# A change to a kernel

A Trainium2 kernel in raw Bass. Each change is traced through the code before it is run; then its result is given, and at the end why.

## The inputs

From the reference program:

~~~python
kernel_name = 'mk_audio_tower_d4_tok_audfeat256_r4_ff6eda'
~~~

The reference program's inputs, by name, type and shape:

~~~text
x: float32 [4, 750, 64]
L0_tok_w_real: float32 [64, 64, 16]
L0_tok_w_imag: float32 [64, 64, 16]
L0_tok_phases: float32 [16]
L0_attn_f_in_w: float32 [256, 64]
L0_attn_f_conv_w: float32 [128, 4]
L0_attn_f_conv_b: float32 [128]
L0_attn_f_xproj_w: float32 [36, 128]
L0_attn_f_dt_w: float32 [128, 4]
L0_attn_f_dt_b: float32 [128]
L0_attn_f_A_log: float32 [128, 16]
L0_attn_f_D: float32 [128]
L0_attn_f_out_w: float32 [64, 128]
L0_attn_b_in_w: float32 [256, 64]
L0_attn_b_conv_w: float32 [128, 4]
L0_attn_b_conv_b: float32 [128]
L0_attn_b_xproj_w: float32 [36, 128]
L0_attn_b_dt_w: float32 [128, 4]
L0_attn_b_dt_b: float32 [128]
L0_attn_b_A_log: float32 [128, 16]
L0_attn_b_D: float32 [128]
L0_attn_b_out_w: float32 [64, 128]
L0_ffn_Wq_pk: float32 [64, 512]
L0_ffn_pk_keys: float32 [2, 64, 8, 32]
L0_ffn_Wq: float32 [64, 512]
L0_ffn_keys_table: float32 [32768, 64]
L0_ffn_values_table: float32 [32768, 64]
L0_ffn_Wo: float32 [512, 64]
L1_attn_A: float32 [64]
L1_attn_B: float32 [64, 64]
L1_attn_C: float32 [64, 64]
L1_attn_h0: float32 [64]
L1_ffn_gamma: float32 [64]
L1_ffn_beta: float32 [64]
L1_ffn_Wr: float32 [64, 8]
L1_ffn_br: float32 [8]
L1_ffn_W1: float32 [8, 64, 128]
L1_ffn_b1: float32 [8, 128]
L1_ffn_W2: float32 [8, 128, 64]
L1_ffn_b2: float32 [8, 64]
L2_attn_wq: float32 [1024, 64]
L2_attn_wkv: float32 [128, 64]
L2_attn_wo: float32 [64, 1024]
L2_attn_q_norm_w: float32 [64]
L2_attn_k_norm_w: float32 [64]
L2_ffn_gate_w: float32 [64, 8]
L2_ffn_gate_b: float32 [8]
L2_ffn_w1: float32 [8, 64, 256]
L2_ffn_b1: float32 [8, 256]
L2_ffn_w2: float32 [8, 256, 64]
L2_ffn_b2: float32 [8, 64]
L3_attn_Wqk: float32 [128, 64]
L3_attn_Wv: float32 [64, 64]
L3_attn_Wpos: float32 [8, 3]
L3_attn_bpos: float32 [8]
L3_attn_Wproj: float32 [64, 64]
L3_attn_bproj: float32 [64]
L3_attn_gating: float32 [8]
L3_ffn_gate_w: float32 [64, 8]
L3_ffn_gate_b: float32 [8]
L3_ffn_W1: float32 [8, 64, 128]
L3_ffn_b1: float32 [8, 128]
L3_ffn_W2: float32 [8, 128, 64]
L3_ffn_b2: float32 [8, 64]
~~~

## The kernel

This version passes the check below. Parts that the changes do not touch are left out, as marked.

~~~python
import numpy as np
import concourse.bass as bass
from concourse import mybir
from concourse.alu_op_type import AluOpType as ALU
ACT = mybir.ActivationFunctionType
AX = mybir.AxisListType
F32 = mybir.dt.float32
BF16 = mybir.dt.bfloat16
U32 = mybir.dt.uint32
I32 = mybir.dt.int32
P = 128
B = 4
S_IN = 750
TAPS = 16
T = S_IN - TAPS + 1
NT = -(-T // P)
TP = NT * P
TAIL = T - (NT - 1) * P
TW = 736
D = 64
XC = TP + TAPS + 1
# ... lines 22 to 24 left out
DI, DS, DTR, DC = 128, 16, 4, 4
PH, NK, DK, TOPK = 8, 64, 32, 16
NKV = NK * NK
ROW = [TOPK // (a + 1) for a in range(TOPK)]
START = [sum(ROW[:a]) for a in range(TOPK)]
NCAND = sum(ROW)
GROUPS = [(a, ROW.count(ROW[a]), ROW[a]) for a in range(TOPK) if a == 0 or ROW[a] != ROW[a - 1]]
E = 8
CAP = -(-5 * B * T // (4 * E))
# ... lines 34 to 45 stand in the diff
    w |= {"pk_wq": (D, PH * D), "pk_wo": (P, 4 * D)}
    w |= {"ssm_A": (D, 1), "ssm_h0": (D, 1), "ssm_B": (D, D), "ssm_C": (D, D)}
    w |= {"gamma": (P, D), "beta": (P, D)}
    for m, f in (("m1", 128), ("m2", 256), ("m3", 128)):
        w |= {m + "_g": (D + 1, E), m + "_w1": (D, E * f), m + "_b1": (P, E * f // P), m + "_w2": (P, E * f // P * D),
# ... lines 51 to 57 stand in the diff
    return {"cv_r": (P, TAPS // 2 * D), "cv_i": (P, TAPS // 2 * D), "cv_ph": (P, TAPS // 2),
            "pk_q": (DK, 2 * PH * D), "pk_k": (DK, 2 * PH * NK)}
def columns(layout):
    at, place = 0, {}
    for name, (rows, cols) in layout.items():
        place[name] = (rows, at, cols)
        at += cols
    return place, at
class Core:
    def __init__(self, nc):
# ... lines 68 to 70 left out
        self.ps = nc.alloc_psum_tensor("psum", [P, 8, 512], F32)
        self.kept = {}
        self.last = None
        def sb(name, shape, dt=F32):
            return nc.alloc_sbuf_tensor(name, shape, dt)
# ... lines 76 to 88 left out
        self.yT = sb("normed_T", [D + 1, TP])
# ... lines 90 to 93 left out
        self.arena = sb("arena", [P, ARENA])
        self.at = 0
        self.kv = sb("gathered", [P, NT, 2, PH * D])
        self.poso = self.kv[:, :, :, :].rearrange("p t s n -> p (t s n)")[:, 0:B * NT * D].rearrange(
            "p (b t d) -> p b t d", b=B, t=NT)
        self.pv = sb("product_values", [P, NT, PH * D])
        n = NT * PH * TOPK
        self.idx, self.idx_next = sb("rows", [P, n], I32), sb("rows_next", [P, 2, n], I32)
        self.wgt, self.wgt_next = sb("row_weights", [P, n]), sb("row_weights_next", [P, 2, n])
        self.fetch = Fetch(self)
    def W(self, name):
        rows, at, cols = self.place[name]
        return self.w[0:rows, at:at + cols]
    def take(self, cols, rows=P, dt=F32):
        at = self.at
        self.at += cols
        assert self.at <= ARENA, (self.at, ARENA)
        v = self.arena[0:rows, at:at + cols]
        return v if dt == F32 else v.bitcast(dt)
    def free(self, at=0):
        self.at = at
    def sems(self, stage, names):
        if stage not in self.kept:
            self.kept[stage] = [self.nc.alloc_semaphore(f"{stage}_{n}") for n in names]
        return self.kept[stage]
# ... lines 119 to 125 left out
HALF = TOPK // 2
SLOTS = 4
LEAD = 2
class Fetch:
    def __init__(self, c):
        self.c = c
        self.rows = [c.nc.alloc_sbuf_tensor(f"fetched_{s}", [P, HALF, 2 * D], F32) for s in range(SLOTS)]
        self.part = c.nc.alloc_sbuf_tensor("fetched_sum", [P, 2 * D], F32)
        self.landed = [c.nc.alloc_semaphore(f"rows_landed_{s}") for s in range(SLOTS)]
        self.used, self.chain = c.nc.alloc_semaphore("rows_used"), c.nc.alloc_semaphore("rows_chain")
# ... lines 136 to 142 left out
    def limit(self):
        return min(self.total, self.eaten + LEAD) * HALF if self.active else 0
    def issue(self, pool, upto, most=1 << 30):
        c = self.c
        while self.active and self.started < upto and most:
            f, k = divmod(self.started, HALF)
            s = f % SLOTS
            if f >= SLOTS and k == 0:
                pool.wait_ge(self.used, f - SLOTS + 1)
            n = f // 2 * TOPK + f % 2 * HALF + k
            pool.indirect_dma_start(self.rows[s][:, k, :], None, self.table,
                                    bass.IndirectOffsetOnAxis(ap=c.idx[:, n:n + 1], axis=0)).then_inc(self.landed[s], 16)
            self.started += 1
            most -= 1
# ... lines 157 to 163 left out
    def link(self, dve, ins):
        self.links += 1
        ins.then_inc(self.chain, 1)
        dve.wait_ge(self.chain, self.links)
    def eat(self, dve):
# ... lines 169 to 177 left out
        nc.vector.tensor_reduce(part if f % 2 else o, rs, AX.X, ALU.add).then_inc(self.used, 1)
# ... lines 179 to 182 left out
    def finish(self):
# ... lines 184 to 186 left out
            def _(dve):
                while self.eaten < self.total:
                    self.eat(dve)
            @block.gpsimd
            def _(pool):
                c.clear(pool, c.last)
                self.issue(pool, self.total * HALF)
                for s in range(SLOTS):
                    pool.wait_ge(self.landed[s], 16 * HALF * (self.total // SLOTS))
        with c.nc.Block() as block:
            @block.gpsimd
            def _(pool):
                pool.dma_reset(range(self.landed[0].num, self.landed[-1].num + 1))
                pool.sem_clear(range(self.landed[0].num, self.chain.num + 1))
        c.last = None
        self.active = False
def linker(eng, sem, start=0):
    n = [start]
    def link(ins):
        n[0] += 1
        ins.then_inc(sem, 1)
        eng.wait_ge(sem, n[0])
    return link
def bc(ap, shape, axis):
    return ap.unsqueeze(axis).to_broadcast(shape)
def setup(c, weights, raw):
# ... lines 213 to 216 left out
    def R(name):
        rows, at, cols = place[name]
# ... lines 219 to 221 left out
    loaded, chain, trig, folded, anz, gz = c.sems("setup", ["loaded", "chain", "trig", "folded", "A", "gate"])
    with nc.Block() as block:
        @block.sync
        def _(sp):
            sp.dma_start(rw[:, :], raw).then_inc(loaded, 16)
            sp.dma_start(c.w[:, :], weights).then_inc(loaded, 16)
        @block.scalar
        def _(act):
            act.wait_ge(loaded, 32)
            for k, d in enumerate("fb"):
                act.activation(c.An[:, k, :], c.W(d + "_alog"), ACT.Exp).then_inc(anz, 1)
            act.activation(c.sg[:, :], c.W("ga_g"), ACT.Sigmoid).then_inc(gz, 1)
            act.wait_ge(trig, 1)
            act.activation(tr[2], tr[0], ACT.Sin, scale=TWO_PI).then_inc(trig, 1)
            act.activation(tr[3], tr[1], ACT.Sin, scale=TWO_PI).then_inc(trig, 1)
# ... lines 237 to 248 left out
            link(nc.vector.tensor_copy(c.bselb[:, :], c.W("bsel")))
# ... lines 250 to 268 left out
        def _(pe):
            pe.wait_ge(loaded, 32)
            for n in range(2 * PH):
                last = pe.matmul(c.ps[0:D, n // PH, n % PH * NK:(n % PH + 1) * NK], R("pk_q")[:, n * D:(n + 1) * D],
                                 R("pk_k")[:, n * NK:(n + 1) * NK], start=True, stop=True)
            last.then_inc(folded, 1)
    c.last = "setup"
TWO_PI = 6.283185307179586
ROUND = 12582912.0
def conv(c, x, b):
# ... lines 279 to 281 left out
    loaded, made = c.sems("conv", ["loaded", "made"])
    with nc.Block() as block:
        @block.sync
        def _(sp):
            sp.dma_start(xT[:, 0:XC - 1], x[bass.ds(b * P, P), :]).then_inc(loaded, 16)
        @block.tensor
        def _(pe):
            pe.wait_ge(loaded, 16)
            for i in range(NT):
                for m in range(TAPS // 2):
                    last = pe.matmul(c.ps[:, 0, i * D:(i + 1) * D], xT[:, i * P + 2 * m:(i + 1) * P + 2 * m],
                                     c.convw[:, m, :], start=(m == 0), stop=(m == TAPS // 2 - 1))
            last.then_inc(made, 1)
        @block.vector
        def _(dve):
            c.fetch.hook(dve, 8)
            c.fetch.hook(dve, 8)
            dve.wait_ge(made, 1)
            nc.vector.tensor_copy(c.h[:, :, :].rearrange("p t d -> p (t d)"), c.ps[:, 0, 0:NT * D])
        @block.gpsimd
        def _(pool):
            c.clear(pool, c.last)
            c.fetch.issue(pool, c.fetch.limit())
    c.last = "conv"
def norm(c, src, affine=None, stage="ln"):
    nc = c.nc
    chain, var, root, normed, turned = c.sems(stage, ["chain", "var", "root", "normed", "turned"])
# ... lines 309 to 311 left out
    with nc.Block() as block:
        @block.vector
        def _(dve):
# ... lines 315 to 320 left out
            nc.vector.tensor_scalar(v, s, 1.0 / D, LN_EPS, ALU.mult, ALU.add).then_inc(var, 1)
            dve.wait_ge(root, 1)
            link(nc.vector.reciprocal(r, std))
            if affine:
                link(nc.vector.tensor_tensor(c.y[:, :, :], c.y[:, :, :], bc(r, full, 2), ALU.mult))
                link(nc.vector.tensor_tensor(c.y[:, :, :], c.y[:, :, :], bc(affine[0], full, 1), ALU.mult))
                nc.vector.tensor_tensor(c.y[:, :, :], c.y[:, :, :], bc(affine[1], full, 1), ALU.add).then_inc(normed, 1)
# ... lines 328 to 331 left out
        def _(pe):
            pe.wait_ge(normed, 1)
            for i in range(NT):
                last = pe.transpose(c.ps[0:D, i // 4, i % 4 * P:(i % 4 + 1) * P], c.y[:, i, :], c.W("ident"))
                if i in (3, NT - 1):
                    last.then_inc(turned, 1)
        @block.scalar
        def _(act):
            act.wait_ge(var, 1)
            nc.scalar.activation(std, v, ACT.Sqrt).then_inc(root, 1)
            for k, (lo, hi) in enumerate(((0, 4), (4, NT))):
                act.wait_ge(turned, k + 1)
                nc.scalar.activation(c.yT[0:D, lo * P:hi * P], c.ps[0:D, k, 0:(hi - lo) * P], ACT.Copy)
        @block.gpsimd
        def _(pool):
            c.clear(pool, c.last)
            c.fetch.issue(pool, c.fetch.limit())
    c.last = stage
def mamba(c):
# ... lines 351 to 354 left out
    xc, sz, dt, dtx = (c.take(TW) for _ in range(4))
    bcb = c.take(TW // 2, 96, BF16)
    dA = [c.take(TW) for _ in range(2)]
    dBu = [c.take(TW) for _ in range(2)]
# ... lines 359 to 365 left out
    (chain, padded, projected, evacuated, convolved, activated, low, lowcopied, dtproj, soft, dtready,
     split, bready, cready, decay, inp, state, outp, summed, gated, aready, prod) = c.sems("mamba", [
# ... lines 368 to 370 left out
    def two(bank, rows=P):
        return c.ps[0:rows, bank:bank + 2, 0:H]
    def halves(v, rows=P):
        return v.rearrange("p (s n) -> p s n", s=2)
    sums = []
    with nc.Block() as block:
        @block.tensor
        def _(pe):
            for k, d in enumerate("fb"):
                if k:
                    pe.wait_ge(outp, DS)
# ... lines 382 to 414 left out
            pe.wait_ge(outp, 2 * DS)
# ... lines 416 to 421 left out
        def _(act):
            for k, d in enumerate("fb"):
# ... lines 424 to 427 left out
                nc.scalar.activation(halves(xin[:, DC - 1:]), two(0), ACT.Copy).then_inc(evacuated, 1)
                act.wait_ge(projected, 2 * k + 2)
                nc.scalar.activation(halves(sz), two(2), ACT.Silu).then_inc(activated, 1)
                act.wait_ge(convolved, 3 * k + 3)
                nc.scalar.activation(xc, v, ACT.Silu, bias=c.W(d + "_cb")).then_inc(activated, 1)
                act.wait_ge(low, k + 1)
                nc.scalar.activation(halves(dlow), two(4, DTR), ACT.Copy).then_inc(lowcopied, 1)
                act.wait_ge(dtproj, k + 1)
                nc.scalar.activation(halves(ea), two(0), ACT.Abs, bias=c.W(d + "_dtb")).then_inc(aready, 1)
                nc.scalar.activation(halves(eb), two(0), ACT.Relu, bias=c.W(d + "_dtb")).then_inc(soft, 1)
                act.wait_ge(aready, 3 * k + 1)
                nc.scalar.activation(ec, ea, ACT.Exp, scale=-1.0).then_inc(aready, 1)
                act.wait_ge(aready, 3 * k + 2)
                nc.scalar.activation(ed, ec, ACT.Ln, bias=1.0).then_inc(aready, 1)
                act.wait_ge(dtready, k + 1)
                for n in range(DS):
# ... lines 444 to 446 left out
                    nc.scalar.activation(dA[g % 2], dt, ACT.Exp, scale=c.An[:, k, n:n + 1]).then_inc(decay, 1)
        @block.vector
        def _(dve):
            link = linker(dve, chain)
            for k, d in enumerate("fb"):
# ... lines 452 to 459 left out
                for j in range(DC - 1):
                    nc.vector.scalar_tensor_tensor(out=v, in0=xin[:, j:j + TW], scalar=cw[:, j:j + 1], in1=v,
                                                   op0=ALU.mult, op1=ALU.add).then_inc(convolved, 1)
                    dve.wait_ge(convolved, 3 * k + j + 1)
                dve.wait_ge(low, k + 1)
                if k:
                    dve.wait_ge(cready, DS)
                link(nc.vector.tensor_copy(halves(bcb[0:32, :]), two(6, 32)))
                link(nc.vector.tensor_tensor(halves(r1), two(6, 32), halves(bcb[0:32, :]), ALU.subtract))
                link(nc.vector.tensor_copy(mid, r1))
                link(nc.vector.tensor_tensor(r2, r1, mid, ALU.subtract))
                link(nc.vector.tensor_copy(bcb[32:64, :], mid))
                nc.vector.tensor_copy(bcb[64:96, :], r2).then_inc(split, 1)
                dve.wait_ge(aready, 3 * k + 3)
                dve.wait_ge(soft, k + 1)
# ... lines 475 to 488 stand in the diff
                        dve.wait_ge(summed, (g - 2) // DS * (DS + 1) + (g - 2) % DS + 2)
                    nc.vector.tensor_tensor(halves(hc[g % 2]), halves(hs[g % 2]), two(o + 2), ALU.mult).then_inc(outp, 1)
                    sums.append((c.fetch.eaten * HALF, c.fetch.limit()))
                    c.fetch.hook(dve, 1.7)
            dve.wait_ge(prod, 1)
            hf = c.h[:, :, :].rearrange("p t d -> p (t d)")
            link(nc.vector.tensor_tensor(hf, hf, c.ps[:, 0, 0:NT * D], ALU.add))
            link(nc.vector.tensor_tensor(c.h[:, :, :], c.h[:, :, :], c.y[:, :, :], ALU.add))
        @block.gpsimd
        def _(pool):
            c.clear(pool, c.last)
            nc.gpsimd.memset(xin[:, 0:DC - 1], 0.0).then_inc(padded, 1)
            for k in range(2):
                nc.gpsimd.memset(yd[k][:, TW:TP], 0.0).then_inc(padded, 1)
            for k, d in enumerate("fb"):
# ... lines 504 to 506 left out
                for n in range(DS):
# ... lines 508 to 510 left out
                    pool.wait_ge(summed, k * (DS + 1) + n + 1)
                    nc.gpsimd.tensor_tensor(yacc, yacc, hc[g % 2], ALU.add).then_inc(summed, 1)
                    c.fetch.issue(pool, sums[g][1], most=2)
                pool.wait_ge(summed, (k + 1) * (DS + 1))
                nc.gpsimd.tensor_tensor(yd[k][:, 0:TW], yacc, sz, ALU.mult).then_inc(gated, 1)
            c.fetch.issue(pool, c.fetch.limit())
    c.last = "mamba"
def topk(c, b):
# ... lines 519 to 522 left out
    rest = c.take(2 * PH * NK).rearrange("p (s h k) -> p s h k", s=2, h=PH)
# ... lines 524 to 530 left out
    pos = c.take(PH * TOPK, dt=U32).rearrange("p (h k) -> p h k", h=PH)
# ... lines 532 to 536 left out
    chain, scored, copied, taken, shift, expd = c.sems("topk", ["chain", "scored", "copied", "taken", "shift", "exp"])
    def largest(dve, link, lists):
        for src, _, top, _ in lists:
# ... lines 540 to 542 left out
        for src, left, top, _ in lists:
# ... lines 544 to 546 left out
        for _, left, top, _ in lists:
# ... lines 548 to 555 left out
    with nc.Block() as block:
        @block.tensor
        def _(pe):
            for i in range(NT):
                if i >= 2:
                    pe.wait_ge(copied, i - 1)
                for s in range(2):
                    last = pe.matmul(c.ps[:, i % 2 * 2 + s, :], c.yT[0:D, i * P:(i + 1) * P],
                                     c.fold[:, s, :, :].rearrange("p h k -> p (h k)"), start=True, stop=True)
                last.then_inc(scored, 1)
        @block.scalar
        def _(act):
            for i in range(NT):
                act.wait_ge(scored, i + 1)
                if i >= 2:
                    act.wait_ge(taken, i - 1)
                nc.scalar.activation(sim[i % 2].rearrange("p (s n) -> p s n", s=2),
                                     c.ps[:, i % 2 * 2:i % 2 * 2 + 2, :], ACT.Copy).then_inc(copied, 1)
# ... lines 574 to 579 left out
        def _(dve):
            link = linker(dve, chain)
            nc.vector.tensor_copy(c.hall[:, one(b), :], c.h[:, :, :].rearrange("p t d -> p (t d)").unsqueeze(1))
            for i in range(NT):
                dve.wait_ge(copied, i + 1)
# ... lines 585 to 603 left out
                nc.vector.tensor_tensor(shifted, best, best[:, :, 0:1].to_broadcast([P, PH, TOPK]),
                                        ALU.subtract).then_inc(shift, 1)
# ... lines 606 to 623 left out
        def _(pool):
            c.clear(pool, c.last)
            c.fetch.issue(pool, c.fetch.limit())
    c.last = "topk"
def pk_project(c, kv, q, kT):
    nc = c.nc
    made, copied = c.sems("pkp", ["made", "copied"])
    n_units = 2 * (PH // 2) + 2 * (PH // 2)
    with nc.Block() as block:
        @block.tensor
        def _(pe):
            u = 0
            for hp in range(PH // 2):
                for s in range(2):
                    if u >= 4:
                        pe.wait_ge(copied, u - 3)
                    pe.matmul(c.ps[:, u % 4, 0:TP // 2], c.W("pk_wq")[:, hp * P:(hp + 1) * P],
                              c.yT[0:D, s * TP // 2:(s + 1) * TP // 2], start=True, stop=True).then_inc(made, 1)
                    u += 1
            for hp in range(PH // 2):
                for s in range(2):
                    pe.wait_ge(copied, u - 3)
# ... lines 646 to 648 left out
                    last.then_inc(made, 1)
                    u += 1
        @block.scalar
        def _(act):
            for u in range(n_units):
                act.wait_ge(made, u + 1)
                hp, s = u % 8 // 2, u % 2
                dst = (q[:, s * NT // 2:(s + 1) * NT // 2, hp, :] if u < 8 else
                       kT[:, hp, s * TP // 2:(s + 1) * TP // 2].rearrange("p (t n) -> p t n", n=P))
                nc.scalar.activation(dst, c.ps[:, u % 4, 0:TP // 2].rearrange("p (t n) -> p t n", n=P), ACT.Copy,
                                     scale=(float(D) ** -0.5 if u < 8 else 1.0)).then_inc(copied, 1)
        @block.vector
        def _(dve):
            nc.vector.tensor_copy(c.pv[:, :, :], c.kv[:, :, 1, :])
        @block.gpsimd
        def _(pool):
            c.clear(pool, c.last)
            c.fetch.issue(pool, c.fetch.limit())
    c.last = "pkp"
def attention(c, heads, span, q, k, v, dv, out, masks=None, rowscale=None, finish=None, pos=None):
    nc = c.nc
    at = c.at
    wide = max(min(span(j)[1] * P, T) - span(j)[0] * P for j in range(NT))
    wide = -(-wide // P) * P
    units = [(j, h) for j in range(NT) for h in range(heads)]
# ... lines 674 to 678 left out
    lin = [c.take(wide) for _ in range(2)] if pos else None
# ... lines 680 to 682 left out
    chain, scored, biased, expd, tready, copy_a, copy_v, summed, normed, linear, lift, back = c.sems(
# ... lines 684 to 691 left out
    def cols(j):
        t0, t1 = span(j)
        return min(t1 * P, T) - t0 * P
# ... lines 695 to 706 left out
    def rows(t):
        return min(P, T - t * P)
    with nc.Block() as block:
        @block.tensor
        def _(pe):
            def scores(u):
# ... lines 713 to 727 left out
                last.then_inc(scored, 1)
# ... lines 729 to 770 left out
        def copy(eng, n):
# ... lines 772 to 775 left out
            parts = [(a, b, P)] if rows(b - 1) == P else [(a, b - 1, P), (b - 1, b, rows(b - 1))]
            ins = None
            for x, y, r in parts:
# ... lines 779 to 781 left out
                if n % 2 == 0:
                    ins = nc.scalar.activation(dst, src, ACT.Copy)
                else:
                    ins = nc.vector.tensor_copy(dst, src)
            ins.then_inc((copy_a, copy_v)[n % 2], 1)
        @block.scalar
        def _(act):
            def lift_sums(j):
                act.wait_ge(summed, of[(j + 1) * heads - 1][-1] + 1)
# ... lines 791 to 803 stand in the diff
                nc.scalar.activation(probs[u % 2][:, 0:w], sc[u % 2][:, 0:w] if pos else S(u, w), ACT.Exp,
                                     bias=nb[:, u:u + 1], scale=rowscale(h, j) if rowscale else 1.0,
                                     accum_out=zs[:, u:u + 1]).then_inc(expd, 1)
                if u:
                    for n in of[u - 1]:
                        if n % 2 == 0:
# ... lines 810 to 817 left out
        def _(dve):
# ... lines 819 to 829 left out
            for u, (j, h) in enumerate(units):
                w = cols(j)
                if pos:
                    dve.wait_ge(linear, u + 1)
                    if u >= 2:
                        dve.wait_ge(expd, u - 1)
                    nc.vector.scalar_tensor_tensor(out=sc[u % 2][:, 0:w], in0=pos.dist2(j), scalar=pos.w2(h),
                                                   in1=lin[u % 2][:, 0:w], op0=ALU.mult, op1=ALU.add).then_inc(scored, 1)
                dve.wait_ge(scored, u + 1)
# ... lines 839 to 842 left out
                else:
                    nc.vector.tensor_reduce(nb[:, u:u + 1], src, AX.X, ALU.max, negate=True).then_inc(biased, 1)
# ... lines 845 to 856 left out
        def _(pool):
            c.clear(pool, c.last)
            c.fetch.issue(pool, c.fetch.limit())
    c.last = "attention"
    c.free(at)
def project(c, src, weight, chunks, bias=None):
    nc = c.nc
    at = c.at
    width = src.shape[2] // chunks
    turned = [c.take(4 * P) for _ in range(2)]
    chain, tready, copied, done = c.sems("project", ["chain", "turned", "copied", "done"])
# ... lines 868 to 871 left out
    with nc.Block() as block:
        @block.tensor
        def _(pe):
            def product(n):
                i, a, b = groups[n]
                pe.wait_ge(copied, n + 1)
# ... lines 878 to 881 left out
            for n, (i, a, b) in enumerate(groups):
                if n >= 2:
                    pe.wait_ge(copied, n - 1)
# ... lines 885 to 892 left out
        def _(act):
            for n, (i, a, b) in enumerate(groups):
                act.wait_ge(tready, n + 1)
                if n >= 2:
                    act.wait_ge(done, n - 1)
                nc.scalar.activation(turned[n % 2][0:width, 0:(b - a) * P], c.ps[0:width, n % 2, 0:(b - a) * P],
                                     ACT.Copy).then_inc(copied, 1)
        @block.vector
        def _(dve):
            link = linker(dve, chain)
            if bias is not None:
                link(nc.vector.tensor_tensor(c.h[:, :, :], c.h[:, :, :], bc(bias, [P, NT, D], 1), ALU.add))
            for _ in groups:
                c.fetch.hook(dve, 1.6)
            dve.wait_ge(done, len(groups))
            hf = c.h[:, :, :].rearrange("p t d -> p (t d)")
            nc.vector.tensor_tensor(hf, hf, c.ps[:, 7, 0:NT * D], ALU.add)
        @block.gpsimd
        def _(pool):
            c.clear(pool, c.last)
            c.fetch.issue(pool, c.fetch.limit())
    c.last = "project"
    c.free(at)
def ssm(c):
# ... lines 917 to 919 left out
    made, ran, out, zero = c.sems("ssm", ["made", "ran", "out", "zero"])
    with nc.Block() as block:
        @block.tensor
        def _(pe):
            for s in range(2):
                last = pe.matmul(c.ps[0:D, s, 0:TW // 2], c.W("ssm_B"), c.yT[0:D, s * (TW // 2):(s + 1) * (TW // 2)],
                                 start=True, stop=True)
            last.then_inc(made, 1)
            pe.wait_ge(ran, 2)
            pe.wait_ge(zero, 1)
            for i in range(NT):
                last = pe.matmul(c.ps[:, 2, i * D:(i + 1) * D], st[:, i * P:(i + 1) * P], c.W("ssm_C"),
                                 start=True, stop=True)
            last.then_inc(out, 1)
        @block.vector
        def _(dve):
            dve.wait_ge(made, 1)
            a = c.W("ssm_A").to_broadcast([D, TW // 2])
            nc.vector.tensor_tensor_scan(st[:, 0:TW // 2], a, c.ps[0:D, 0, 0:TW // 2], c.W("ssm_h0"), ALU.mult,
                                         ALU.add).then_inc(ran, 1)
            dve.wait_ge(ran, 1)
            nc.vector.tensor_tensor_scan(st[:, TW // 2:TW], a, c.ps[0:D, 1, 0:TW // 2],
                                         st[:, TW // 2 - 1:TW // 2], ALU.mult, ALU.add).then_inc(ran, 1)
            dve.wait_ge(out, 1)
            hf = c.h[:, :, :].rearrange("p t d -> p (t d)")
            nc.vector.tensor_tensor(hf, hf, c.ps[:, 2, 0:NT * D], ALU.add)
        @block.gpsimd
        def _(pool):
            c.clear(pool, c.last)
            nc.gpsimd.memset(st[:, TW:TP], 0.0).then_inc(zero, 1)
            c.fetch.issue(pool, c.fetch.limit())
    c.last = "ssm"
def experts(c, m, kind, func, nf):
    nc = c.nc
    c.free()
    HB = TP // 2
# ... lines 956 to 966 left out
    chain, gated, h1, act_done, downed, yused, sh, exd, hot, counted = c.sems(
# ... lines 968 to 971 left out
    with nc.Block() as block:
# ... lines 973 to 1010 left out
        def _(act):
# ... lines 1012 to 1016 left out
            for n, (e, f) in enumerate(steps):
# ... lines 1018 to 1021 left out
                nc.scalar.activation(hid[n % 3].rearrange("p (s n) -> p s n", s=2),
                                     c.ps[:, n % 2 * 2:n % 2 * 2 + 2, 0:HB], func, bias=b1).then_inc(act_done, 1)
        @block.vector
        def _(dve):
# ... lines 1026 to 1031 left out
            else:
                link(nc.vector.tensor_reduce(s1, lg, AX.X, ALU.max))
                nc.vector.tensor_tensor(t8, lg, bc(s1, full8, 2), ALU.subtract).then_inc(sh, 1)
# ... lines 1035 to 1047 left out
            if kind == "capacity":
                nc.vector.tensor_tensor(eq0, eq0, bc(c.W("valid"), full8, 2), ALU.mult).then_inc(hot, 1)
# ... lines 1050 to 1062 left out
            else:
                link(nc.vector.tensor_tensor(eq1, iota, bc(topf[:, :, 1], full8, 2), ALU.is_equal))
                if kind == "top2_logits":
                    nc.vector.tensor_tensor(s1, top[:, :, 1], top[:, :, 0], ALU.subtract).then_inc(sh, 1)
# ... lines 1067 to 1070 left out
                    w0, w1 = s4, s3
                else:
                    w0, w1 = top[:, :, 0], top[:, :, 1]
# ... lines 1074 to 1100 left out
        def _(pool):
            c.clear(pool, c.last)
            c.fetch.issue(pool, c.fetch.limit())
    c.last = m
def rotary(c, q, kT, v, rs):
    nc = c.nc
    at = c.at
    HB = TP // 2
# ... lines 1109 to 1111 left out
    chain, made, prod, rot, sqd, vready, normq, root, summed = c.sems(
        "rotary", ["chain", "made", "products", "rotated", "squared", "v", "square_sums", "root", "means"])
    units = [(hp, s) for hp in range(QH // 2 + 1) for s in range(2)]
    NQ = QH // 2
    def halves(v):
        return v.rearrange("p (t n) -> p t n", n=P)
# ... lines 1118 to 1120 left out
    with nc.Block() as block:
        @block.tensor
        def _(pe):
# ... lines 1124 to 1138 left out
            for u, (hp, s) in enumerate(units):
# ... lines 1140 to 1145 left out
                pe.matmul(c.ps[:, 2 * (u % 3) + 1, 0:HB], ws, x, start=True, stop=True).then_inc(made, 1)
                if u >= 2 and units[u - 2][0] < NQ:
                    squares(u - 2)
            pe.wait_ge(prod, 2 * len(units))
# ... lines 1150 to 1165 left out
        def _(dve):
            link = linker(dve, chain)
            for u, (hp, s) in enumerate(units):
                dve.wait_ge(made, u + 1)
                nc.vector.tensor_tensor(dst(hp, s), halves(c.ps[:, 2 * (u % 3), 0:HB]),
                                        halves(c.W("cos")[:, s * HB:(s + 1) * HB]), ALU.mult).then_inc(prod, 1)
                nc.vector.tensor_tensor(tmp[u % 2], halves(c.ps[:, 2 * (u % 3) + 1, 0:HB]),
                                        halves(c.W("sin")[:, s * HB:(s + 1) * HB]), ALU.mult).then_inc(prod, 1)
                dve.wait_ge(prod, 2 * u + 2)
                nc.vector.tensor_tensor(dst(hp, s), dst(hp, s), tmp[u % 2], ALU.add).then_inc(rot, 1)
                c.fetch.hook(dve, 4.0)
            dve.wait_ge(normq, len(units))
            nc.vector.tensor_scalar(ssq, c.ps[:, 6, 0:NT * QH], 1.0 / D, RMS_EPS, ALU.mult, ALU.add).then_inc(summed, 1)
            nc.vector.tensor_scalar(rk.rearrange("p (s n) -> p s n", s=2), c.ps[:, 0:2, 0:HB], 1.0 / D, RMS_EPS,
                                    ALU.mult, ALU.add).then_inc(summed, 1)
# ... lines 1181 to 1186 left out
        def _(pool):
            c.clear(pool, c.last)
            c.fetch.issue(pool, c.fetch.limit())
            c.fetch.issue(pool, c.fetch.limit())
    c.last = "rotary"
    c.free(at)
def gated_value(c, b):
    nc = c.nc
    (made,) = c.sems("gv", ["made"])
    with nc.Block() as block:
        @block.tensor
        def _(pe):
            for i in range(NT):
                last = pe.matmul(c.ps[:, 0, i * D:(i + 1) * D], c.yT[0:D, i * P:(i + 1) * P], c.W("ga_v"),
                                 start=True, stop=True)
            last.then_inc(made, 1)
        @block.vector
        def _(dve):
            nc.vector.tensor_copy(c.hall[:, one(b), :], c.h[:, :, :].rearrange("p t d -> p (t d)").unsqueeze(1))
            dve.wait_ge(made, 1)
            nc.vector.tensor_copy(c.vall[:, :, :, one(b), :].rearrange("p t h b d -> p (t h) (b d)"),
                                  c.ps[:, 0, 0:NT * D].rearrange("p (n d) -> p n d", d=GD))
        @block.gpsimd
        def _(pool):
            c.clear(pool, c.last)
            c.fetch.issue(pool, c.fetch.limit())
    c.last = "gv"
class Distances:
    def __init__(self, c, dist, dist2, bias):
        self.c, self.t, self.t2, self.bias = c, dist, dist2, bias
    def dist(self, j):
        return self.t[:, DOFF - j * P:DOFF - j * P + T]
    def dist2(self, j):
        return self.t2[:, DOFF - j * P:DOFF - j * P + T]
    def w0(self, h):
        return self.c.W("ga_wpos")[:, 3 * h:3 * h + 1]
    def w2(self, h):
        return self.c.W("ga_wpos")[:, 3 * h + 2:3 * h + 3]
    def b(self, h):
        return self.bias[:, h:h + 1]
# ... lines 1227 to 1232 stand in the diff
        @block.sync
        def _(sp):
            sp.dma_start(t, dist).then_inc(loaded, 16)
# ... lines 1236 to 1241 stand in the diff
            link(nc.vector.scalar_tensor_tensor(out=bias, in0=w[:, :, 1], scalar=0.0, in1=c.W("ga_bpos"),
                                                op0=ALU.mult, op1=ALU.add))
        @block.gpsimd
        def _(pool):
            c.clear(pool, c.last)
            c.fetch.issue(pool, c.fetch.limit())
    c.last = "dist"
    def finish(j, z, rz, o, link):
        link(nc.vector.tensor_tensor(a, rz, c.sg[:, :], ALU.mult))
        link(nc.vector.tensor_tensor(c.poss[:, j, :], a, z, ALU.mult))
        shape = [P, GH, B, GD]
        return nc.vector.tensor_tensor(c.poso[:, :, j, :].rearrange("p b (h d) -> p h b d", h=GH),
                                       o.rearrange("p (h b d) -> p h b d", h=GH, b=B),
                                       a.unsqueeze(2).unsqueeze(3).to_broadcast(shape), ALU.mult)
    attention(c, GH, lambda j: (0, NT), None, None,
              lambda h, t: c.vall[0:min(P, T - t * P), t, h, :, :].rearrange("p b d -> p (b d)"), B * GD, None,
              finish=finish, pos=Distances(c, t, t2, bias))
def gated_load(c, b, pcur, v, also_clear):
    nc = c.nc
    with nc.Block() as block:
        @block.vector
        def _(dve):
            nc.vector.tensor_copy(c.h[:, :, :].rearrange("p t d -> p (t d)").unsqueeze(1), c.hall[:, one(b), :])
            nc.vector.tensor_copy(pcur.rearrange("p t d -> p (t d)"),
                                  c.poso[:, one(b), :, :].rearrange("p b t d -> p (b t d)"))
            nc.vector.memset(v, 0.0)
        @block.gpsimd
        def _(pool):
            c.clear(pool, c.last, *also_clear)
            c.fetch.issue(pool, c.fetch.limit())
# ... lines 1272 to 1307 stand in the diff
    full = (NT - 1) * P
    with nc.Block() as block:
        @block.sync
        def _(sp):
            o = out[one(b), 0:full, :].rearrange("b (t p) d -> p (b t) d", p=P)
            sp.dma_start(o, c.h[:, 0:NT - 1, :]).then_inc(stored, 16)
            sp.dma_start(out[one(b), full:T, :].rearrange("b p d -> (b p) d"), c.h[0:TAIL, NT - 1, :]).then_inc(stored, 16)
            sp.wait_ge(stored, 32)
        @block.gpsimd
        def _(pool):
            c.clear(pool, c.last)
            c.fetch.issue(pool, c.fetch.limit())
    c.last = "store"
def swap(c, rows=None, load=None):
# ... lines 1322 to 1324 left out
        def _(dve):
            if load is not None:
                nc.vector.tensor_copy(c.h[:, :, :].rearrange("p t d -> p (t d)").unsqueeze(1), c.hall[:, one(load), :])
            if rows is not None:
                nc.vector.tensor_copy(c.idx[:, :].unsqueeze(1), c.idx_next[:, one(rows), :])
                nc.vector.tensor_copy(c.wgt[:, :].unsqueeze(1), c.wgt_next[:, one(rows), :])
        @block.gpsimd
        def _(pool):
            c.clear(pool, c.last)
    c.last = None
# ... lines 1335 to 1340 left out
def back(c, b, fetch=None):
# ... lines 1342 to 1381 left out
def audio_tower(nc, x, weights, raw, dist, table, out, stop=99, dump=None):
# ... lines 1383 to 1386 left out
    swap(c, rows=0)
# ... lines 1388 to 1391 left out
    swap(c, rows=1, load=0)
    back(c, 0, fetch=lambda: gather(8.6))
    front(c, x, 3)
    c.fetch.finish()
    with nc.Fori(2, B) as b:
        swap(c, rows=b - 2, load=b - 1)
        back(c, b - 1, fetch=lambda: gather(6.6))
        c.fetch.finish()
    swap(c, load=B - 1)
    back(c, B - 1)
# ... lines 1402 to 1409 stand in the diff
        part, wsum, rsum = c.take(GH), c.take(GH), c.take(GH)
        at = c.at
        c.sems("store", ["stored"])
        gated_load(c, b, pcur, v, ("store",))
        norm(c, c.h[:, :, :])
        gated_project(c, q, k, v)
        def finish(j, z, rz, sums, link):
            shape = [P, GH, GD]
            oj = o[:, j, :].rearrange("p (h d) -> p h d", h=GH)
            link(nc.vector.tensor_tensor(part, rz, c.omg[:, :], ALU.mult))
            link(nc.vector.tensor_tensor(wsum, part, z, ALU.mult))
            link(nc.vector.tensor_tensor(wsum, wsum, c.poss[:, j, :], ALU.add))
            link(nc.vector.reciprocal(rsum, wsum))
# ... lines 1423 to 1432 stand in the diff
        experts(c, "m3", "top2_probs", ACT.Gelu, 1)
        store(c, out, b)
def shape_constants():
    p = np.arange(P)
    big = np.float32(-1e30)
    q, k = p[:, None], p[None, :]
    freqs = np.float32(10000.0) ** (np.float32(-2.0) * np.arange(D // 2, dtype=np.float32) / np.float32(D))
    theta = np.arange(TP, dtype=np.float32)[None, :] * freqs.astype(np.float32)[:, None]
    cos, sin = np.cos(theta), np.sin(theta)
    sgn = np.stack([-sin, sin], axis=1).reshape(D, TP)
    valid = np.ones((P, NT), np.float32)
    valid[TAIL:, NT - 1] = 0
    bsel = np.concatenate([np.eye(32, dtype=np.float32)] * 3)
    return {
        "ident": np.eye(P), "cos": np.tile(np.repeat(cos, 2, axis=0), (2, 1)), "sin": np.tile(sgn, (2, 1)),
        "masks": np.concatenate([np.where(k < q, big, 0), np.where(k > q, big, 0)], axis=1),
# ... lines 1449 to 1455 stand in the diff
    a = np.zeros((P, total), np.float32)
    for name, (rows, at, cols) in place.items():
        a[0:rows, at:at + cols] = np.asarray(parts[name], np.float32).reshape(rows, cols)
    return a
def lay_out(n):
    w = shape_constants()
    col = lambda a: np.asarray(a).reshape(-1, 1)
    wide = lambda a: np.broadcast_to(np.asarray(a).reshape(1, -1), (P, np.asarray(a).size))
    for d in "fb":
        g = lambda s: np.asarray(n[f"L0_attn_{d}_{s}"])
# ... lines 1466 to 1475 left out
    for m, pre, names in (("m1", "L1_ffn_", ("Wr", "br", "W1", "b1", "W2", "b2")),
                          ("m2", "L2_ffn_", ("gate_w", "gate_b", "w1", "b1", "w2", "b2")),
                          ("m3", "L3_ffn_", ("gate_w", "gate_b", "W1", "b1", "W2", "b2"))):
        gw, gb, w1, b1, w2, b2 = (np.asarray(n[pre + s]) for s in names)
        f = w1.shape[2]
        w |= {m + "_g": np.concatenate([gw, gb[None]]), m + "_w1": w1.transpose(1, 0, 2),
              m + "_b1": b1.reshape(E, f // P, P).transpose(2, 1, 0),
              m + "_w2": w2.reshape(E, f // P, P, D).transpose(2, 1, 0, 3), m + "_b2": b2.reshape(1, -1)}
    wq, wkv, wo = (np.asarray(n["L2_attn_" + s]) for s in ("wq", "wkv", "wo"))
    swap = lambda a: a.reshape(-1, 2, D)[:, ::-1].reshape(-1, D)
    twice = lambda a: np.concatenate([a, a])
    wk, wv = wkv[:D], wkv[D:]
    w |= {"wa_q": wq.T, "wa_qs": swap(wq).T, "wa_k": twice(wk).T, "wa_ks": twice(swap(wk)).T, "wa_v": wv.T,
# ... lines 1489 to 1499 stand in the diff
    ph = np.asarray(n["L0_tok_phases"]).reshape(TAPS // 2, 2)
    pq = np.asarray(n["L0_ffn_Wq_pk"]).reshape(D, 2 * PH, DK).transpose(2, 1, 0)
    pk = np.asarray(n["L0_ffn_pk_keys"]).transpose(3, 0, 2, 1)
    raw = {"cv_r": taps(n["L0_tok_w_real"]), "cv_i": taps(n["L0_tok_w_imag"]), "cv_ph": np.repeat(ph.T, D, axis=0),
           "pk_q": pq, "pk_k": pk}
    x = np.asarray(n["x"])
    xp = np.zeros((B, 2, D, XC - 1), np.float32)
    xp[:, 0, :, :S_IN] = x.transpose(0, 2, 1)
    xp[:, 1, :, :S_IN - 1] = x.transpose(0, 2, 1)[:, :, 1:]
    dist = (np.arange(DCOLS)[None, :] - DOFF - np.arange(P)[:, None]).astype(np.float32)
    table = np.concatenate([np.asarray(n["L0_ffn_keys_table"]), np.asarray(n["L0_ffn_values_table"])], axis=1)
    return {"x": xp.reshape(B * P, XC - 1), "weights": packed(weight_layout(), w), "raw": packed(setup_layout(), raw),
            "dist": dist, "table": table}
# ... lines 1513 to 1522 left out
~~~

## The check

Each version is built for the chip and then run in the instruction-level simulator with its race detector on. The run must end, and the outputs must be finite and agree with the reference within bounds. A version can fail by a data race, a semaphore race, a deadlock, NaN or inf, wrong values, a read of memory that it has not written, or a refusal by the build. The simulator fills memory that was never written with NaN and refuses most reads of bytes that still belong to an earlier tile.

## Change 1, to the kernel above

~~~diff
--- before.py
+++ after.py
@@ -34,12 +34,14 @@
 QH, WINDOW = 16, 128
 RMS_EPS = 1.1920929e-07
 GH, GD = 8, 8
+SPLIT = 3
+GK = SPLIT * 32
 DOFF = (NT - 1) * P
 DCOLS = DOFF + T
 def weight_layout():
     w = {"ident": (P, P), "cos": (P, TP), "sin": (P, TP), "masks": (P, 2 * P), "blockones": (P, P),
          "ones": (P, P), "tri": (P, P), "iota": (P, 64), "headoff": (P, PH * TOPK), "valid": (P, NT),
-         "bsel": (96, 32)}
+         "bsel": (96, 32), "parts": (P, SPLIT)}
     for d in "fb":
         w |= {d + "_in": (D, 2 * DI), d + "_cw": (DI, DC), d + "_cb": (DI, 1), d + "_xp": (DI, DTR + 2 * DS),
               d + "_dtw": (DTR, DI), d + "_dtb": (DI, 1), d + "_alog": (DI, DS), d + "_D": (DI, 1), d + "_out": (DI, D)}
@@ -51,7 +53,7 @@
               m + "_b2": (1, E * D)}
     w |= {"wa_q": (D, QH * D), "wa_qs": (D, QH * D), "wa_k": (D, P), "wa_ks": (D, P), "wa_v": (D, D),
           "wa_qn": (P, 1), "wa_kn": (P, 1), "wa_o": (P, QH * D * D // P)}
-    w |= {"ga_q": (D, 2 * P), "ga_k": (D, 2 * P), "ga_v": (D, D), "ga_wpos": (P, GH * 3), "ga_bpos": (P, GH),
+    w |= {"ga_q": (D, D), "ga_k": (D, D), "ga_v": (D, D), "ga_wpos": (P, GH * 3), "ga_bpos": (P, GH),
           "ga_g": (P, GH), "ga_o": (D, D), "ga_ob": (P, D)}
     return w
 def setup_layout():
@@ -475,14 +477,18 @@
                 nc.vector.tensor_tensor(dt, eb, ed, ALU.add).then_inc(dtready, 1)
                 dve.wait_ge(dtready, k + 1)
                 link(nc.vector.tensor_tensor(dtx, dt, xc, ALU.mult))
+                def state_input(g):
+                    dve.wait_ge(bready, g + 1)
+                    nc.vector.tensor_tensor(halves(dBu[g % 2]), halves(dtx), two(4 * (g % 2)), ALU.mult).then_inc(inp, 1)
+                state_input(k * DS)
                 for n in range(DS):
                     g = k * DS + n
                     o = 4 * (g % 2)
-                    dve.wait_ge(bready, g + 1)
-                    nc.vector.tensor_tensor(halves(dBu[g % 2]), halves(dtx), two(o), ALU.mult).then_inc(inp, 1)
                     dve.wait_ge(decay, g + 1)
                     dve.wait_ge(inp, g + 1)
                     nc.vector.tensor_tensor_scan(hs[g % 2], dA[g % 2], dBu[g % 2], 0.0, ALU.mult, ALU.add).then_inc(state, 1)
+                    if n + 1 < DS:
+                        state_input(g + 1)
                     dve.wait_ge(cready, g + 1)
                     dve.wait_ge(state, g + 1)
                     if g >= 2:
@@ -791,13 +797,18 @@
                 if j:
                     act.wait_ge(back, j)
                 nc.scalar.activation(lifted, O(j), ACT.Copy).then_inc(lift, 1)
+            def line(u):
+                j, h = units[u]
+                if u >= 2:
+                    act.wait_ge(scored, u - 1)
+                nc.scalar.activation(lin[u % 2][:, 0:cols(j)], pos.dist(j), ACT.Identity, scale=pos.w0(h),
+                                     bias=pos.b(h)).then_inc(linear, 1)
+            if pos:
+                line(0)
             for u, (j, h) in enumerate(units):
                 w = cols(j)
-                if pos:
-                    if u >= 2:
-                        act.wait_ge(scored, u - 1)
-                    nc.scalar.activation(lin[u % 2][:, 0:w], pos.dist(j), ACT.Identity, scale=pos.w0(h),
-                                         bias=pos.b(h)).then_inc(linear, 1)
+                if pos and u + 1 < len(units):
+                    line(u + 1)
                 act.wait_ge(biased, u + 1)
                 if u >= 2:
                     act.wait_ge(tready, of[u - 2][-1] + 1)
@@ -1227,6 +1238,8 @@
 def positional(c, dist):
     nc = c.nc
     c.free()
+    c.repeated = [c.fetch.rows[s][0:D, :, :].rearrange("p k n -> p (k n)")[:, 0:GH * GK].rearrange(
+        "p (h r) -> p h r", h=GH) for s in range(2)]
     t, t2, bias, a = c.take(DCOLS), c.take(DCOLS), c.take(GH), c.take(GH)
     loaded, chain = c.sems("dist", ["loaded", "chain"])
     with nc.Block() as block:
@@ -1236,6 +1249,10 @@
         @block.vector
         def _(dve):
             link = linker(dve, chain)
+            for s in range(2):
+                w = c.W("ga_k" if s else "ga_q").rearrange("p (h d) -> p h d", d=GD)
+                for n in range(GK // GD):
+                    nc.vector.tensor_copy(c.repeated[s][:, :, n * GD:(n + 1) * GD], w)
             dve.wait_ge(loaded, 16)
             link(nc.vector.tensor_tensor(t2, t, t, ALU.mult))
             w = c.W("ga_wpos").rearrange("p (h k) -> p h k", k=3)
@@ -1272,36 +1289,89 @@
     c.last = None
 def gated_project(c, q, k, v):
     nc = c.nc
-    made, copied = c.sems("gp", ["made", "copied"])
+    at = c.at
+    made, first, rest, second, whole, chain = c.sems("gp", ["made", "first", "rest", "second", "whole", "chain"])
     HB = TP // 2
+    r = [c.take(TP, GK) for _ in range(3)]
+    a1, a2 = ([c.take(TP // 2, GK, BF16) for _ in range(2)] for _ in range(2))
+    a3 = c.take(TP // 2, GK, BF16)
+    units = [(h, s) for h in range(GH) for s in range(2)]
+    scale = (float(GD) ** -0.5, 1.0)
+    mask = [c.W("parts")[0:GK, m:m + 1] for m in range(SPLIT)]
+    def X(u):
+        return c.ps[0:GK, u % 3 * 2:u % 3 * 2 + 2, 0:HB]
+    def halves(x):
+        return x.rearrange("p (s n) -> p s n", s=2)
+    def one_part(u):
+        h, s = units[u]
+        return q[:, h, :] if s == 0 else a1[u // 2 % 2]
     with nc.Block() as block:
         @block.tensor
         def _(pe):
-            for u in range(8):
-                g, s = u // 2 % 2, u % 2
-                if u >= 4:
-                    pe.wait_ge(copied, u - 3)
-                pe.matmul(c.ps[:, u % 4, 0:HB], c.W("ga_q" if u < 4 else "ga_k")[:, g * P:(g + 1) * P],
-                          c.yT[0:D, s * HB:(s + 1) * HB], start=True, stop=True).then_inc(made, 1)
             for i in range(NT):
-                last = pe.matmul(c.ps[:, 4, i * D:(i + 1) * D], c.yT[0:D, i * P:(i + 1) * P], c.W("ga_v"),
+                last = pe.matmul(c.ps[:, 6, i * D:(i + 1) * D], c.yT[0:D, i * P:(i + 1) * P], c.W("ga_v"),
                                  start=True, stop=True)
             last.then_inc(made, 1)
+            for u, (h, s) in enumerate(units):
+                if u >= 3:
+                    pe.wait_ge(rest, u - 2)
+                w = c.repeated[s][:, h, :]
+                for n in range(2):
+                    last = pe.matmul(X(u)[:, n, :], w, c.yT[0:D, n * HB:(n + 1) * HB], start=True, stop=True)
+                last.then_inc(made, 1)
         @block.scalar
         def _(act):
-            for u in range(8):
-                g, s = u // 2 % 2, u % 2
-                act.wait_ge(made, u + 1)
-                nc.scalar.activation((q if u < 4 else k)[:, g, s * HB:(s + 1) * HB], c.ps[:, u % 4, 0:HB], ACT.Copy,
-                                     scale=(float(GD) ** -0.5 if u < 4 else 1.0)).then_inc(copied, 1)
-            act.wait_ge(made, 9)
+            def parts(u):
+                h, s = units[u]
+                act.wait_ge(rest, u + 1)
+                if u >= 2:
+                    act.wait_ge(whole, u - 1)
+                if s == 0:
+                    nc.scalar.activation(q[32:64, h, :], r[u % 3][32:64, :], ACT.Copy).then_inc(second, 1)
+                else:
+                    nc.scalar.activation(k[:, h, :], a1[u // 2 % 2], ACT.Copy, scale=mask[0]).then_inc(second, 1)
+                nc.scalar.activation(a2[u % 2], r[u % 3], ACT.Copy).then_inc(second, 1)
+            act.wait_ge(made, 1)
             nc.scalar.activation(v.rearrange("p t (h r) -> p (t h) r", r=32)[:, :, 0:GD],
-                                 c.ps[:, 4, 0:NT * D].rearrange("p (n d) -> p n d", d=GD), ACT.Copy)
+                                 c.ps[:, 6, 0:NT * D].rearrange("p (n d) -> p n d", d=GD), ACT.Copy)
+            for u, (h, s) in enumerate(units):
+                act.wait_ge(made, u + 2)
+                if s and u >= 4:
+                    act.wait_ge(whole, u - 3)
+                nc.scalar.activation(halves(one_part(u)), X(u), ACT.Copy, scale=scale[s]).then_inc(first, 1)
+                if u:
+                    parts(u - 1)
+            parts(len(units) - 1)
+        @block.vector
+        def _(dve):
+            link = linker(dve, chain)
+            def join(u):
+                h, s = units[u]
+                dve.wait_ge(second, 2 * u + 2)
+                if s == 0:
+                    nc.vector.tensor_tensor(q[64:96, h, :], r[u % 3][64:96, :], a2[u % 2][64:96, :],
+                                            ALU.subtract).then_inc(whole, 1)
+                else:
+                    kh = k[:, h, :]
+                    link(nc.vector.tensor_tensor(a3, r[u % 3], a2[u % 2], ALU.subtract))
+                    link(nc.vector.scalar_tensor_tensor(out=kh, in0=a2[u % 2], scalar=mask[1], in1=kh,
+                                                        op0=ALU.mult, op1=ALU.add))
+                    nc.vector.scalar_tensor_tensor(out=kh, in0=a3, scalar=mask[2], in1=kh,
+                                                   op0=ALU.mult, op1=ALU.add).then_inc(whole, 1)
+            for u, (h, s) in enumerate(units):
+                dve.wait_ge(first, u + 1)
+                if u >= 3:
+                    dve.wait_ge(whole, u - 2)
+                nc.vector.scalar_tensor_tensor(out=halves(r[u % 3]), in0=X(u), scalar=scale[s],
+                                               in1=halves(one_part(u)), op0=ALU.mult, op1=ALU.subtract).then_inc(rest, 1)
+                if u:
+                    join(u - 1)
+            join(len(units) - 1)
         @block.gpsimd
         def _(pool):
             c.clear(pool, c.last)
-            c.fetch.issue(pool, c.fetch.limit())
     c.last = "gp"
+    c.free(at)
 def store(c, out, b):
     nc = c.nc
     (stored,) = c.sems("store", ["stored"])
@@ -1402,8 +1472,10 @@
     positional(c, dist)
     with nc.Fori(0, B) as b:
         c.free()
-        q = c.take(2 * TP).rearrange("p (g n) -> p g n", g=2)
-        k = c.take(2 * TP).rearrange("p (g n) -> p g n", g=2)
+        halfway = B * NT * D
+        q, k = (a[0:GK, at:at + GH * TP // 2].bitcast(BF16).rearrange("p (h n) -> p h n", h=GH) for a, at in (
+            (c.pv[:, :, :].rearrange("p t n -> p (t n)"), 0),
+            (c.kv[:, :, :, :].rearrange("p t s n -> p (t s n)"), halfway)))
         v = c.take(NT * GH * 32).rearrange("p (t n) -> p t n", t=NT)
         o = c.take(NT * D).rearrange("p (t d) -> p t d", d=D)
         pcur = c.take(NT * D).rearrange("p (t d) -> p t d", d=D)
@@ -1423,10 +1495,9 @@
             link(nc.vector.tensor_tensor(oj, sums.rearrange("p (h r) -> p h r", h=GH)[:, :, 0:GD], bc(part, shape, 2), ALU.mult))
             link(nc.vector.tensor_tensor(o[:, j, :], o[:, j, :], pcur[:, j, :], ALU.add))
             return nc.vector.tensor_tensor(oj, oj, bc(rsum, shape, 2), ALU.mult)
-        rows = lambda h: slice(h % 4 * 32, h % 4 * 32 + GD)
         attention(c, GH, lambda j: (0, NT),
-                  lambda h, j: q[rows(h), h // 4, j * P:(j + 1) * P],
-                  lambda h, lo, hi: k[rows(h), h // 4, lo:hi],
+                  lambda h, j: q[:, h, j * P:(j + 1) * P],
+                  lambda h, lo, hi: k[:, h, lo:hi],
                   lambda h, t: v[0:min(P, T - t * P), t, h * 32:(h + 1) * 32], 32, o, finish=finish)
         project(c, o, lambda m: c.W("ga_o"), 1, bias=c.W("ga_ob"))
         norm(c, c.h[:, :, :])
@@ -1449,7 +1520,7 @@
         "blockones": (q // D == k // D), "ones": np.ones((P, P)), "tri": (q <= k),
         "iota": np.broadcast_to(np.arange(64), (P, 64)),
         "headoff": np.broadcast_to(np.repeat(np.arange(PH) * NKV, TOPK), (P, PH * TOPK)),
-        "valid": valid, "bsel": bsel,
+        "valid": valid, "bsel": bsel, "parts": (p[:, None] % 32 // GD == np.arange(SPLIT)),
     }
 def packed(layout, parts):
     place, total = columns(layout)
@@ -1489,11 +1560,7 @@
           "wa_qn": col(twice(np.asarray(n["L2_attn_q_norm_w"]))), "wa_kn": col(twice(np.asarray(n["L2_attn_k_norm_w"]))),
           "wa_o": rows128(wo.T)}
     wqk = np.asarray(n["L3_attn_Wqk"])
-    def spread(a):
-        o = np.zeros((GH, 32, D), np.float32)
-        o[:, :GD] = a.reshape(GH, GD, D)
-        return o.reshape(2 * P, D).T
-    w |= {"ga_q": spread(wqk[:D]), "ga_k": spread(wqk[D:]), "ga_v": np.asarray(n["L3_attn_Wv"]).T,
+    w |= {"ga_q": wqk[:D].T, "ga_k": wqk[D:].T, "ga_v": np.asarray(n["L3_attn_Wv"]).T,
           "ga_wpos": wide(n["L3_attn_Wpos"]), "ga_bpos": wide(n["L3_attn_bpos"]), "ga_g": wide(n["L3_attn_gating"]),
           "ga_o": np.asarray(n["L3_attn_Wproj"]).T, "ga_ob": wide(n["L3_attn_bproj"])}
     taps = lambda a: np.asarray(a).reshape(D, D, TAPS // 2, 2).transpose(3, 1, 2, 0)
~~~

### Trace

1. The hunks in order.
- Constants: `SPLIT = 3`, `GK = 96`; a weight `parts` of (128, 3).
- `ga_q` and `ga_k` shrink to (64, 64).
- `mamba`: the dBu product moves one step ahead through `state_input`; it touches dBu, `inp`, `bready` and PSUM banks 0-1 or 4-5.
- `attention`: `line(u)` moves one unit ahead; it touches `lin`, `linear` and `scored`.
- `positional`: `c.repeated` is laid over `fetch.rows[0]` and `[1]`, with 24 DVE copies.
- `gated_project` is rewritten, with six semaphores, r/a1/a2/a3, and banks 0-6.
- `audio_tower`: q and k move to `c.pv` and `c.kv` as bf16, with new attention lambdas.
- Host side: `parts` values, and `spread` removed.

2. Sizes. T = 735, NT = 6, TP = 768, HB = 384. Each `fetch.rows` row holds 8·128 = 1024 columns; 8·96 = 768 fit. `c.pv` has 6·512 = 3072 columns and q needs 8·768/2 = 3072, exactly filling it. `c.kv` has 6144; k occupies 1536 to 4608, while `poso` occupies 0 to 1536. No overlap with the saved positional outputs.

3. Mamba: can dBu be overwritten early, or the lookahead wait for ever? At g = 5 the scan reads dBu[1]; then `state_input(6)` writes dBu[0], last read by scan 4. Trip 4 waited `state` ≥ 5, so that scan is finished. `inp` stands at 6 when the scan of g = 5 waits for 6. At n = 15 the guard `n + 1 < DS` prevents crossing; g = 16 is started by `state_input(k * DS)` behind the dtx link.

4. The lookahead wait `bready` ≥ 7 comes before `outp` 6 is produced. The PE loop, lines 382 to 414, is left out. Product 6 reuses the banks of product 4, whose `inp` 5 and even whose `outp` 5 were issued by the end of trip 4. A PE release based on either reader of the old pair is therefore available. The printed lines show no cycle.

5. Attention: `line(u+1)` waits `scored` ≥ u. At u = 0, `line(1)` needs no wait. At u = 2, `line(3)` waits `scored` ≥ 2, so unit 1 has been combined and lin[1] is free. DVE reaches that after `linear` 2, already issued, and without needing exp(2). In the middle, unit u-1 on DVE needs `expd` ≥ u-2, already issued. At u = 47 no line is made, so `linear` ends at 48. The cycle suspected here is absent.

6. `c.repeated`: who writes it, and can a gather still land there? `finish` waits for all `landed` counts and sets `active = False`; `limit()` then gives 0. The last `back` has no fetch. The DVE copies write columns n·8 to n·8+8 for n = 0..11, all 96 per head, from a (64, 8, 8) weight view. They are in an earlier block than the PE readers, as with `c.h` from `conv` to `norm`.

7. `gated_project` PSUM. V goes to bank 6 and gives `made` 1. X(u) uses banks 0-1, 2-3, 4-5. At u = 3, PE waits `rest` ≥ 1: DVE has finished X(0), and it began only after `first` 1, so ACT had finished too. At u = 15 the wait is `rest` ≥ 13, covering unit 12 in the same banks. ACT reads X(u) at `made` u+2; the Trainium skill states that matmuls complete in program order. DVE reads a bank pair only after ACT is done with it, so the bank collision rule is kept. Both matmuls of a unit have their own bank with `start=True`.

8. The q path: does a part overwrite something still read? ACT writes all 96 partitions of q[:, h]; DVE subtracts them into r and raises `rest` u+1. Only then does `parts` overwrite 32:64; DVE overwrites 64:96 after `second` ≥ 2u+2. Both DVE SBUF inputs start at partition 64, one quadrant, and the output starts there too.

9. Reuse of r, a2 and a1. r[0] is rewritten at u = 3 behind `whole` ≥ 1; that join itself waited for both ACT reads. a2[0] at u = 2 waits `whole` ≥ 1, so join(0) is done. a1[0] is written at u = 1 and again at u = 5 behind `whole` ≥ 2, after ACT's k copy and join(1). a3 of join(3) is written at DVE trip 4, after `whole` ≥ 2, which covers join(1)'s read. The three k writes are ordered by `second`, one link, and `whole`; links also close the a3 and kh same-engine reads.

10. Deadlock. On trip 4 ACT issues first(4), then parts(3), waiting `rest` ≥ 4 and `whole` ≥ 2. DVE trip 3 gives `rest` 4 after `first` 4; join(1) sits in DVE trip 2 and needs `second` 4, from ACT trip 2. All lie behind. At the end parts(15) waits `rest` 16 and `whole` 14, and join(15) waits `second` 32 = 2·16. The counts match.

11. Arithmetic. Partition p carries q part p//32 and k part p%32//8; dimension p%8 follows from the repeated weights. Group 3 has all masks zero, so k is zero there. That yields all nine products of three bf16 parts, about fp32 accuracy. The k sums add disjoint values, exact in bf16. Weight transposition gives column h·8+d, matching the view. Columns up to 768 come from yT, whose two ACT writes cover TP.

12. Operands. fp32 weights meet fp32 yT; bf16 q meets bf16 k on the same 96 partitions. `scale=mask[0]` is a per-partition pointer scale, which the Trainium skill lists for ACTIVATE; whether the builder limits it for Copy is not stated. The fp32 pointer scalar beside bf16 streams is allowed on VectorE. Attention's score lines 713 to 727 are left out; the lambdas keep their argument meaning.

13. Space. The projection takes 2304 + 1536 + 384 = 4224 arena columns, over roughly 2330 live. `mamba`'s printed takes alone are 6256 before hs, hc and others, and the old q and k freed 3072. The six semaphores are a small addition.

14. Weighing. No fault was met. The riskiest new access is the rotating r/a2 reuse across ACT and DVE, closed by `dve.wait_ge(whole, u - 2)` and `act.wait_ge(whole, u - 1)`. The forecast is a pass, with residual doubt at the hidden mamba PE loop and the Copy pointer scale.

Verdict before the run: it passes the check (chance of passing: 83 in 100).

### Result

The version passed the check.

## Why change 1 passed

A near version failed with a data race:

~~~text
RaceCondition: Single-core race (core 0)
WRITE(arena) without proper synchronization with prior op READ(arena) which is DVE instruction #7707, but this WRITE is only synchronized with DVE instructions through #7705.
Prior Instruction I-34422 : DVE TensorTensor wait:S[gp_second]>=2 out=[dt.bfloat16@product_values_set+393216:[[6144, 32], [1, 768]]] in=[dt.float32@arena_set+784664:[[12224, 32], [1, 768]], dt.bfloat16@arena_set+1573936:[[24448, 32], [1, 768]]] op=AluOpType.subtract  update:S[gp_whole]++1
[cut]
~~~

From that version to this one:

~~~diff
--- before.py
+++ after.py
@@ -1293,5 +1293,5 @@
     made, first, rest, second, whole, chain = c.sems("gp", ["made", "first", "rest", "second", "whole", "chain"])
     HB = TP // 2
-    r = [c.take(TP, GK) for _ in range(2)]
+    r = [c.take(TP, GK) for _ in range(3)]
     a1, a2 = ([c.take(TP // 2, GK, BF16) for _ in range(2)] for _ in range(2))
     a3 = c.take(TP // 2, GK, BF16)
@@ -1328,8 +1328,8 @@
                     act.wait_ge(whole, u - 1)
                 if s == 0:
-                    nc.scalar.activation(q[32:64, h, :], r[u % 2][32:64, :], ACT.Copy).then_inc(second, 1)
+                    nc.scalar.activation(q[32:64, h, :], r[u % 3][32:64, :], ACT.Copy).then_inc(second, 1)
                 else:
                     nc.scalar.activation(k[:, h, :], a1[u // 2 % 2], ACT.Copy, scale=mask[0]).then_inc(second, 1)
-                nc.scalar.activation(a2[u % 2], r[u % 2], ACT.Copy).then_inc(second, 1)
+                nc.scalar.activation(a2[u % 2], r[u % 3], ACT.Copy).then_inc(second, 1)
             act.wait_ge(made, 1)
             nc.scalar.activation(v.rearrange("p t (h r) -> p (t h) r", r=32)[:, :, 0:GD],
@@ -1350,9 +1350,9 @@
                 dve.wait_ge(second, 2 * u + 2)
                 if s == 0:
-                    nc.vector.tensor_tensor(q[64:96, h, :], r[u % 2][64:96, :], a2[u % 2][64:96, :],
+                    nc.vector.tensor_tensor(q[64:96, h, :], r[u % 3][64:96, :], a2[u % 2][64:96, :],
                                             ALU.subtract).then_inc(whole, 1)
                 else:
                     kh = k[:, h, :]
-                    link(nc.vector.tensor_tensor(a3, r[u % 2], a2[u % 2], ALU.subtract))
+                    link(nc.vector.tensor_tensor(a3, r[u % 3], a2[u % 2], ALU.subtract))
                     link(nc.vector.scalar_tensor_tensor(out=kh, in0=a2[u % 2], scalar=mask[1], in1=kh,
                                                         op0=ALU.mult, op1=ALU.add))
@@ -1361,5 +1361,7 @@
             for u, (h, s) in enumerate(units):
                 dve.wait_ge(first, u + 1)
-                nc.vector.scalar_tensor_tensor(out=halves(r[u % 2]), in0=X(u), scalar=scale[s],
+                if u >= 3:
+                    dve.wait_ge(whole, u - 2)
+                nc.vector.scalar_tensor_tensor(out=halves(r[u % 3]), in0=X(u), scalar=scale[s],
                                                in1=halves(one_part(u)), op0=ALU.mult, op1=ALU.subtract).then_inc(rest, 1)
                 if u:
~~~

The easiest place to break was the reuse of `r` in `gated_project`. With three buffers, unit u writes the buffer that `join(u - 3)` read, and `dve.wait_ge(whole, u - 2)` stands before that write. At u = 3 the wait is for `whole` 1, raised by `join(0)`. That join had waited `second` ≥ 2, so both ACT copies of unit 0 were done too.

The near version had two buffers and no such wait. Its message names the read: wait `S[gp_second]>=2`, update `S[gp_whole]++1`, which is the subtract of `join(0)`. The fp32 input offset, 784664 − 64·12224 = 2328, is the first column after the live takes (1536 + 384 + 384 + 24), so it is `r[0]`. The write is cut from the message; likely it is unit 2's write to `r[u % 2]`, the next DVE instruction. It waited only for `first` 3, which follows `parts(0)` and its `rest` 1 on ACT. That fits "through #7705" if #7705 is unit 0's write.

The deciding rule comes from the message: DVE program order alone does not order a write behind an earlier DVE read. The Trainium skill's VectorE page measures only the read-after-write form, so harm on a chip is not shown (not run).

The trace in hindsight. The forecast was right. Step 9 decided it: "r[0] is rewritten at u = 3 behind `whole` ≥ 1", and step 14 named the same wait as the line that closes the riskiest reuse. Step 4 rested on the left-out PE loop of `mamba`, and step 12 left open the pointer scale on the Copy activation and the left-out score lines of `attention`. The pass settles these for the build and the simulator only. Step 13's arena sum has no printed limit beside it; the message's row step of 12224 columns supplies one, and 2328 + 4224 = 6552 fits.

To carry over. When a rotating buffer is rewritten by the engine that last read it, check for a wait or an explicit drain that shows that very read complete; the count of such a wait must reach at least that read, here `whole` ≥ u − 2 for three buffers.
